# A change to a kernel

A Trainium2 kernel in raw Bass. Each change is traced through the code before it is run; then its result is given, and at the end why.

## The inputs

From the reference program:

~~~python
kernel_name = 'mk_cond_resid_d4_seqx_r4_8ca259'
~~~

The reference program's inputs, by name, type and shape:

~~~text
x: float32 [64, 64, 512]
itok_B_0_3: int32 [64]
itok_B_0_6: int32 [64]
itok_B_0_7: int32 [64]
itok_B_1_198: int32 [64]
L0_cond_W_base: float32 [512, 512]
L0_cond_Wt: float32 [512, 512]
L0_cond_A: float32 [4, 16, 512]
L0_cond_B_w: float32 [4, 512, 16]
L0_cond_Wp: float32 [512, 512]
L0_cond_scaling: float32 [4]
L1_cond_W: float32 [512, 512]
L1_cond_A: float32 [8, 16, 512]
L1_cond_Bm: float32 [8, 512, 16]
L1_cond_scalings: float32 [8]
L2_cond_weights: float32 [8, 64, 64]
L3_cond_weights: float32 [200, 64, 64]
~~~

## The kernel

This version passes the check below. Parts that the changes do not touch are left out, as marked.

~~~python
from contextlib import ExitStack
import concourse.bass as bass
from concourse import mybir
ALU = mybir.AluOpType
ACT = mybir.ActivationFunctionType
F32 = mybir.dt.float32
F32R = mybir.dt.float32r
I32 = mybir.dt.int32
PART = 128
BATCH = 64
SEQ = 64
D = 512
RANK = 16
E0 = 4
E1 = 8
E2 = 8
E3 = 200
KC = D // PART
PAIRS = BATCH * SEQ // PART
QUAD = 4
QUADS = PAIRS // QUAD
W3_FIRST = 12
# ... lines 23 to 25 left out
EF = E0 * E1
ZR = 4 * RANK
W2J = E2 * SEQ // PART
def wait(eng, sem, value):
    if not isinstance(value, int) or value > 0:
        eng.wait_ge(sem, value)
def build(nc, x, e0_ids, e1_ids, e2_ids, e3_ids, w_base, w_t, a0, b0, w_p, s0, w1, a1, b1, s1, w2, w3, out):
    ctx = ExitStack()
    with ctx:
        def sb(name, shape, dt=F32, of=ctx):
            return of.enter_context(nc.sbuf_tensor(name, shape, dt))
        def sem(name):
            return ctx.enter_context(nc.semaphore(name))
        v_table = nc.dram_tensor("v_table", [EF * RANK + R1, D], F32, kind="Internal").ap()
# ... lines 40 to 43 left out
        ids_row = sb("ids_row", [1, 4, BATCH], I32)
        ids_f = sb("ids_f", [1, 4, BATCH], F32R)
        ones_row = sb("ones_row", [1, PART], F32R)
# ... lines 47 to 63 left out
        g01 = sb("g01", [PART, 2, KC, D], F32R)
# ... lines 65 to 69 left out
        v_sel = sb("v_sel", [PART, 2, D])
        o_sb = sb("o_sb", [PART, QUAD, D])
# ... lines 72 to 75 left out
        yy = [sb(f"yy{u}", [PART, KC, 2, PART], F32R) for u in range(QUAD)]
# ... lines 77 to 108 left out
        y_ps = ctx.enter_context(nc.psum_tensor("y_ps", [PART, QUAD, D], F32))
        o_ps = [ctx.enter_context(nc.psum_tensor(f"o_ps{n}", [PART, D], F32)) for n in range(QUAD)]
        bank = [y_ps[:, 0, :], y_ps[:, 1, :], y_ps[:, 2, :], o_ps[2][:, :],
                o_ps[0][:, :], o_ps[1][:, :], y_ps[:, 3, :], o_ps[3][:, :]]
        ones_set = sem("ones_set")
        ident_set = sem("ident_set")
        ident2_set = sem("ident2_set")
        ids_in, ids_f_set = sem("ids_in"), sem("ids_f_set")
        ids_spread, ids_set = sem("ids_spread"), sem("ids_set")
        a1_in = sem("a1_in")
        w1_in = [sem(f"w1_in{k}") for k in range(KC)]
# ... lines 120 to 136 left out
        x_in = [sem(f"x_in{h}") for h in range(2)]
        y_done, yh_set, yl_set = sem("y_done"), sem("yh_set"), sem("yl_set")
        yf_set = sem("yf_set")
        u_placed = sem("u_placed")
        z_done, z_set = sem("z_done"), sem("z_set")
        v_in = sem("v_in")
        v_done = sem("v_done")
        o_done, o_set, o_set_dve = sem("o_done"), sem("o_set"), sem("o_set_dve")
        o_out = [sem(f"o_out{h}") for h in range(2)]
        x_rows = x.rearrange("(n b) s d -> n (b s) d", b=2).rearrange("n p d -> p n d")
        out_rows = out.rearrange("(n b) s d -> n (b s) d", b=2).rearrange("n p d -> p n d")
        w3_flat = w3.rearrange("e c d -> (e c) d")
        ORDER = {"g1_0": 0, "g1_0d": 2, "g1_1": 1, "g1_2": 2, "g1_3": 6, "wpT_0": 0, "wpT_1": 1, "wpT_2": 2, "wpT_3": 6,
                 "a1T": 0, "a0T": 2, "w2T": 1, "vu": 6, "vuT": 0, "gu1T": 2, "v1": 1, "cross": 6,
                 "gu1": 2, "v0g1": 6,
                 "g01_0": 4, "g01_1": 5, "v_0": 1, "v_1": 2, "v_2": 0, "v_3": 6, "g01_2": 3, "g01_3": 7}
        ACT_STEPS = ["g1_0", "g1_0d", "g1_1", "wb_high_1", "g1_2", "g1_3", "wpT_0", "wb_high_2", "wpT_2", "a1T", "wb_high_3",
                     "vu", "v0T", "gu1T", "v1", "vuT", "gu1", "v0g1", "v0g1_both",
                     "g01_0", "g01_1", "g01_2", "g01_3"]
        DVE_STEPS = ["wb_high_0", "wb_high_0d", "wb_low_0", "g1_0", "g1_0d", "g1_1", "wb_low_1", "g1_2", "g1_3",
                     "wpT_1", "wb_low_2", "wpT_3", "a0T", "a1T", "w2T_0", "w2T", "wb_low_3",
                     "vuT", "cross_lows", "cross", "cross_even", "cross_odd", "v0g1",
                     "v_2", "v_1", "v_3", "v_0",
                     "g01_0", "g01_1", "g01_2", "g01_3"]
        ACT_DONE = {name: n + 1 for n, name in enumerate(ACT_STEPS)}
        DVE_DONE = {name: n + 1 for n, name in enumerate(DVE_STEPS)}
        place = {name: n for n, name in enumerate(ORDER)}
        def y_of(u):
            at = D // 2 * (u % 2)
            return y_ps[:, u // 2 * 2:u // 2 * 2 + 2, at:at + D // 2].rearrange("p b (k t) -> p b k t", k=KC)
        p_bank = y_ps[:, 1, 0:QUAD * SEQ]
        def y_count(i, u):
            return u + 1 if isinstance(i, int) and i == 0 else QUAD * i + (u + 2) % QUAD + 1
        def z_rows(u, b):
            at = SEQ // 2 * (2 * (u % 2) + (b + u // 2) % 2)
            return slice(at, at + SEQ // 2)
        def bank_of(name):
            return bank[ORDER[name]]
        block = ctx.enter_context(nc.Block())
        @block.sync
        def _(sp):
            w1_rows = w1.rearrange("(c p) (k d) -> p k c d", p=PART, d=PART)
            wb_rows = w_base.rearrange("(c p) d -> p c d", p=PART)
            wp_rows = w_p.rearrange("(c p) d -> p c d", p=PART)
            def load_wb(k):
                sp.dma_start(wb_sb[:, k, :], wb_rows[:, k, :]).then_inc(wb_in[k], 16)
            for k in range(KC):
                sp.dma_start(w1_sb[:, k, :, :], w1_rows[:, k, :, :]).then_inc(w1_in[k], 16)
                if k < 2:
                    load_wb(k)
            for h in range(2):
                sp.dma_start(wp_sb[:, 2 * h:2 * h + 2, :], wp_rows[:, 2 * h:2 * h + 2, :]).then_inc(wp_in[h], 16)
            load_wb(2)
            sp.dma_start(a1_sb[:, :], a1.rearrange("f r d -> (f r) d")).then_inc(a1_in, 16)
            sp.dma_start(a0_sb[:, :], a0.rearrange("e r d -> (e r) d")).then_inc(a0_in, 16)
            sp.dma_start(w2_sb[:, :, :], w2.rearrange("e (a j) d -> (e a) j d", j=W2J)).then_inc(w2_in, 16)
            sp.dma_start(s0_sb[:, :], s0.partition_broadcast(PART)).then_inc(b0_in, 16)
            sp.dma_start(b0_sb[:, :, :, :], b0.rearrange("e (p s) r -> p e s r", s=KC)).then_inc(b0_in, 16)
            sp.dma_start(wt_sb[:, :, :], w_t.rearrange("(c p) d -> p c d", p=PART)).then_inc(wt_in, 16)
            load_wb(3)
            sp.dma_start(s1_sb[:, :], s1.partition_broadcast(PART)).then_inc(b1_in, 16)
            sp.dma_start(b1_sb[:, :, :, :], b1.rearrange("e (p s) r -> p e s r", s=KC)).then_inc(b1_in, 16)
            def load(i, h):
                if isinstance(i, int) and i < 2:
                    wait(sp, y_done, 2 * i * (h + 1))
                else:
                    wait(sp, y_done, QUAD * (i - 1) + QUAD - 2 * h)
                sp.dma_start(x_raw[:, 2 * h:2 * h + 2, :],
                             x_rows[:, bass.ds(QUAD * i + 2 * h, 2), :]).then_inc(x_in[h], 16)
            def store_last(u):
                if u % 2 == 1 and u < QUAD - 1:
                    sp.wait_ge(o_set_dve, 2 * (QUADS - 1) + 1)
                else:
                    sp.wait_ge(o_set, 2 * (QUADS - 1) + (u + 1) // 2 + 1)
                sp.dma_start(out_rows[:, PAIRS - QUAD + u, :], o_sb[:, u, :]).then_inc(o_out[u // 2], 16)
            def store(i, h):
                sp.wait_ge(o_set, 2 * i + h + 1)
                sp.wait_ge(o_set_dve, 2 * i + h + 1)
                sp.dma_start(out_rows[:, bass.ds(QUAD * i + 2 * h, 2), :],
                             o_sb[:, 2 * h:2 * h + 2, :]).then_inc(o_out[h], 16)
            for h in range(2):
                load(0, h)
            sp.wait_ge(setup_act, ACT_DONE["v1"])
            sp.dma_start(v_table[EF * RANK:, :], v1[:, :]).then_inc(table_out, 16)
            load(1, 0)
            for g in (2, 1, 3, 0):
                sp.wait_ge(setup_dve, DVE_DONE[f"v_{g}"])
                sp.dma_start(v_table[PART * g:PART * g + PART, :], v_tab[:, g, :]).then_inc(table_out, 16)
            load(1, 1)
            sp.wait_ge(v_in, 32)
            for h in (1, 0):
                load(2, h)
            store(0, 0)
            def turn(i, more=True):
                store(i - 1, 1)
                if more:
                    for h in (1, 0):
                        load(i + 2, h)
                store(i, 0)
            with sp.Fori(1, QUADS - 2) as i:
                turn(i)
            turn(QUADS - 2, more=False)
            store(QUADS - 2, 1)
            for u in range(QUAD):
                store_last(u)
            for h in range(2):
                sp.wait_ge(o_out[h], 16 * (QUADS - 1) + 32)
        @block.gpsimd
        def _(pool):
            nc.gpsimd.memset(ident[:, :], 0.0).then_inc(ones_set, 1)
            nc.gpsimd.iota(lane[:, :], pattern=[[0, PAIRS]], base=0, channel_multiplier=1).then_inc(iota_set, 1)
            nc.gpsimd.memset(owner[:, :], 1.0).then_inc(ones_set, 1)
            pool.wait_ge(ones_set, 2)
            nc.gpsimd.affine_select(out=ident[:, :], in_=ident[:, :], compare_op=ALU.not_equal, fill=1.0,
                                    base=0, pattern=[[-1, PART]], channel_multiplier=1).then_inc(ident_set, 1)
            nc.gpsimd.affine_select(out=owner[:, :], in_=owner[:, :], compare_op=ALU.is_ge, fill=0.0,
                                    base=0, pattern=[[-RANK, E1]], channel_multiplier=1).then_inc(ones_set, 1)
            pool.wait_ge(ones_set, 3)
            nc.gpsimd.affine_select(out=owner[:, :], in_=owner[:, :], compare_op=ALU.is_ge, fill=0.0,
                                    base=RANK - 1, pattern=[[RANK, E1]], channel_multiplier=-1).then_inc(ident_set, 1)
            def gather_w3(pairs):
                for j in pairs:
                    pool.indirect_dma_start(
                        out=w3_all[:, j, :], out_offset=None, in_=w3_flat,
                        in_offset=bass.IndirectOffsetOnAxis(ap=w3_rows[:, j:j + 1], axis=0)
                    ).then_inc(w3_in[min(j // QUAD, 2)] if j < W3_FIRST else w3_more, 16)
            def fetch_v(i):
                wait(pool, v_done, 2 * QUAD * i)
                for h in range(2):
                    pool.indirect_dma_start(
                        out=v_sel[:, h, :], out_offset=None, in_=v_table,
                        in_offset=bass.IndirectOffsetOnAxis(ap=v_rows[:, h, i:i + 1], axis=0)
                    ).then_inc(v_in, 16)
            def place_u(i, h):
                code = pool.value_load(ef_code2[0:1, bass.ds(QUAD // 2 * i + h, 1)], min_val=0, max_val=(E0 * E1) ** 4 - 1)
                for u in range(2):
                    for b in range(2):
                        at = 5 * (2 * u + b)
                        for part, e in ((0, (code >> at) & (E0 - 1)), (1, ((code >> (at + 2)) & (E1 - 1)) + E0)):
                            nc.gpsimd.tensor_copy(
                                u_sel[2 * h + u][:, :, b, RANK * part:RANK * part + RANK],
                                u_tab[:, :, bass.ds(e, 1), :].rearrange("p k a r -> p k (a r)")
                            ).then_inc(u_placed, 1)
            def plus_wb(k):
                pool.wait_ge(wb_in[k], 16)
                blk = wb_sb[:, k, PART * k:PART * k + PART]
                nc.gpsimd.tensor_tensor(blk, blk, ident[:, :], ALU.add).then_inc(wb_plus, 1)
# ... lines 284 to 300 left out
            def gather_turn(i):
                first = W3_FIRST + W3_TURN * i
                if first < PAIRS:
                    wait(pool, w3_more, 16 * W3_TURN * i)
                    gather_w3(range(first, first + W3_TURN))
# ... lines 306 to 323 left out
        def _(act):
            for n, t in enumerate((e0_ids, e1_ids, e2_ids, e3_ids)):
                act.dma_start(ids_row[:, n, :], t.partition_broadcast(1)).then_inc(ids_in, 16)
            def read(name, dst, src):
                act.wait_ge(setup_ps, place[name] + 1)
                nc.scalar.activation(dst, src, ACT.Copy).then_inc(setup_act, 1)
            def high(dst, src):
                nc.scalar.activation(dst, src, ACT.Copy).then_inc(setup_act, 1)
            def high_wb(k):
                act.wait_ge(wb_plus, k + 1)
                high(wb[:, 0, k, :], wb_sb[:, k, :])
            def read_g1(k):
                read(f"g1_{k}", g1[:, 0, k, :], bank_of(f"g1_{k}"))
# ... lines 337 to 351 left out
            read("v1", v1[:, :].rearrange("p (n s) -> p s n", s=KC),
                 bank_of("v1").rearrange("p (s n) -> p s n", s=KC))
            act.wait_ge(setup_dve, DVE_DONE["vuT"])
            read("vuT", u_tab[:, :, 0:E0, :].rearrange("p k e r -> p k (e r)"), vuT[:, :, 1, :])
            read("gu1", u_tab[:, :, E0:, :].rearrange("p k f r -> p k (f r)"),
                 bank_of("gu1").rearrange("p (k r) -> p k r", k=KC))
            def high_y(i, u):
                act.wait_ge(yf_set, y_count(i, u))
                wait(act, o_done, QUAD * (i - 1) + u + 1)
                nc.scalar.activation(yy[u][:, :, 0, :], y_all[u][:, :, :], ACT.Copy).then_inc(yh_set, 1)
            def copy_p(i):
                act.wait_ge(p_done, 2 * QUAD * (i + 1))
                wait(act, y_done, QUAD * i)
                nc.scalar.activation(p_now[:, :, :], p_bank.rearrange("p (n d) -> p n d", d=SEQ),
                                     ACT.Copy).then_inc(p_set, 1)
            def copy_half_z(h):
                act.wait_ge(z_done, h + 1)
                nc.scalar.activation(z[:, h, :], y_ps[:, 0, SEQ * h:SEQ * h + SEQ], ACT.Copy).then_inc(z_set, 1)
            def copy_z(i, bank):
                act.wait_ge(z_done, i + 2)
                act.wait_ge(v_done, 2 * QUAD * i)
                nc.scalar.activation(z[:, :, :], bank[:, 0:2 * SEQ].rearrange("p (h t) -> p h t", h=2),
                                     ACT.Copy).then_inc(z_set, 1)
            def copy_out(i, u, by=None):
                if by is None:
                    act.wait_ge(o_done, QUAD * i + u + 1)
                else:
                    act.wait_ge(v_done, by)
                wait(act, o_out[u // 2], 16 * i)
                nc.scalar.activation(o_sb[:, u, :], o_ps[u][:, :], ACT.Copy).then_inc(o_set, 1)
            def turn(i, more=True):
                if more:
                    copy_p(i + 1)
                high_y(i, 3)
                copy_z(i, o_ps[0] if more else y_ps[:, 0, :])
                if more:
                    high_y(i + 1, 0)
                    copy_out(i, 0)
                    high_y(i + 1, 1)
                    copy_out(i, 2)
                    high_y(i + 1, 2)
            copy_p(0)
            read("v0g1", v0g1_low[:, :], bank_of("v0g1")[R0:, :])
            act.wait_ge(setup_dve, DVE_DONE["v0g1"])
            high(v0g1[R0:, :], v0g1[0:R0, :])
            def read_g01(k):
                read(f"g01_{k}", g01[:, 0, k, :], bank_of(f"g01_{k}"))
            high_y(0, 0)
            for k in range(2):
                read_g01(k)
            high_y(0, 1)
            for k in range(2, KC):
                read_g01(k)
            copy_half_z(0)
            copy_p(1)
            for u in range(2, QUAD):
                high_y(0, u)
            copy_half_z(1)
            for u in range(3):
                high_y(1, u)
            for u in (0, 2):
                copy_out(0, u, by=2 * QUAD)
            with act.Fori(1, QUADS - 1) as i:
                turn(i)
            turn(QUADS - 1, more=False)
            copy_out(QUADS - 1, 0, by=2 * QUAD * QUADS)
            copy_out(QUADS - 1, 2)
            act.wait_ge(o_done, PAIRS)
            act.wait_ge(o_out[1], 16 * (QUADS - 1))
            nc.scalar.activation(o_sb[:, QUAD - 1, :], o_ps[QUAD - 1][:, :], ACT.Copy).then_inc(o_set, 1)
        @block.vector
        def _(dve):
            def link(ins):
                steps[0] += 1
                ins.then_inc(code_step, 1)
                dve.wait_ge(code_step, steps[0])
            steps = [0]
            def find_w3_rows():
                dve.wait_ge(iota_set, 1)
                for b in range(2):
                    half = slice(SEQ * b, SEQ * b + SEQ)
                    link(nc.vector.tensor_scalar(lane64[half, :], lane[half, :], float(-SEQ * b), None, ALU.add))
                    last = nc.vector.scalar_tensor_tensor(
                        out=w3_rows[half, :], in0=ids[half, 3, :].rearrange("p (j b) -> p b j", b=2)[:, b],
                        scalar=float(SEQ), in1=lane64[half, :], op0=ALU.mult, op1=ALU.add)
                    if b == 0:
                        link(last)
                last.then_inc(rows_set, 1)
            def find_row_shift():
                dve.wait_ge(iota_set, 1)
                even = owner[:, :].rearrange("p (j two) -> p two j", two=2)[:, 0]
                link(nc.vector.tensor_tensor(is_e2[:, :], even[:, 0:2], even[:, 2:4], ALU.add))
                link(nc.vector.tensor_tensor(is_e[:, :], is_e2[:, 0:1], is_e2[:, 1:2], ALU.add))
                for g in range(4):
                    rows = slice(2 * RANK * g, 2 * RANK * g + 2 * RANK)
                    link(nc.vector.scalar_tensor_tensor(
                        out=row_shift[rows, :], in0=is_e[rows, :], scalar=float(RANK - EF * RANK), in1=lane[rows, 0:1],
                        op0=ALU.mult, op1=ALU.add))
                    link(nc.vector.tensor_scalar(row_shift[rows, :], row_shift[rows, :],
                                                 float(EF * RANK - RANK - 2 * RANK * g), None, ALU.add))
            def find_v_rows():
# ... lines 453 to 455 left out
                link(nc.vector.tensor_tensor(ef_ids[:, 1, :], ef_ids[:, 0, :],
                                             is_e[:, :].to_broadcast([PART, BATCH]), ALU.mult))
                link(nc.vector.tensor_tensor(ef_ids[:, 2, :], ef_ids[:, 1, :], ids[:, 1, :], ALU.add))
                for g in range(4):
                    rows = slice(2 * RANK * g, 2 * RANK * g + 2 * RANK)
                    step = 5 - 2 * (g % 2)
                    pick = ef_ids[rows, 2, :].rearrange("p (i c) -> p c i", i=QUADS)[:, g:g + step + 1:step]
                    nc.vector.scalar_tensor_tensor(
                        out=v_rows[rows, :, :], in0=pick, scalar=float(RANK),
                        in1=row_shift[rows, :].unsqueeze(2).to_broadcast([2 * RANK, 2, QUADS]),
                        op0=ALU.mult, op1=ALU.add).then_inc(v_rows_set, 1)
            def scale(n, b_in, b_sb, b_by, s_sb):
                dve.wait_ge(b_in, 32)
                nc.vector.tensor_tensor(b_by[:, :, :, :].rearrange("p s e r -> p e s r"), b_sb[:, :, :, :],
                                        s_sb[:, :].unsqueeze(2).unsqueeze(3).to_broadcast([PART, n, KC, RANK]),
                                        ALU.mult).then_inc(b_scaled, 1)
            def read(name, dst, src, in1, op):
                dve.wait_ge(setup_ps, place[name] + 1)
                nc.vector.tensor_tensor(dst, src, in1, op).then_inc(setup_dve, 1)
            def low(dst, src, high, ready):
                dve.wait_ge(setup_act, ACT_DONE[ready])
                nc.vector.tensor_tensor(dst, src, high.bitcast(F32), ALU.subtract).then_inc(setup_dve, 1)
            def read_low(name, dst, src, high):
                dve.wait_ge(setup_act, ACT_DONE[name])
                read(name, dst, src, high.bitcast(F32), ALU.subtract)
            def low_wb(k):
                if k == 0:
                    dve.wait_ge(setup_dve, DVE_DONE["wb_high_0d"])
                    nc.vector.tensor_tensor(wb[:, 1, 0, :], wb_sb[:, 0, :], wb[:, 0, 0, :].bitcast(F32),
                                            ALU.subtract).then_inc(setup_dve, 1)
                else:
                    low(wb[:, 1, k, :], wb_sb[:, k, :], wb[:, 0, k, :], f"wb_high_{k}")
            def low_g1(k):
                read_low(f"g1_{k}", g1[:, 1, k, :], bank_of(f"g1_{k}"), g1[:, 0, k, :])
            link(nc.vector.memset(one[:, :], 1.0))
            nc.vector.tensor_copy(ones_row[:, :], one[:, :]).then_inc(ids_f_set, 1)
            dve.wait_ge(ident_set, 2)
            for b in range(2):
                half = slice(SEQ * b, SEQ * b + SEQ)
                nc.vector.tensor_copy(ident2[half, :], ident[half, half]).then_inc(ident2_set, 1)
            find_row_shift()
            dve.wait_ge(wb_in[0], 16)
            nc.vector.tensor_copy(wb[:, 0, 0, PART:], wb_sb[:, 0, PART:]).then_inc(setup_dve, 1)
            dve.wait_ge(wb_plus, 1)
            nc.vector.tensor_copy(wb[:, 0, 0, 0:PART], wb_sb[:, 0, 0:PART]).then_inc(setup_dve, 1)
            low_wb(0)
            read_low("g1_0", g1[:, 1, 0, PART:], bank_of("g1_0")[:, PART:], g1[:, 0, 0, PART:])
            read_low("g1_0d", g1[:, 1, 0, 0:PART], bank_of("g1_0d")[:, 0:PART], g1[:, 0, 0, 0:PART])
            dve.wait_ge(ids_in, 64)
            nc.vector.tensor_copy(ids_f[:, :, :], ids_row[:, :, :]).then_inc(ids_f_set, 1)
            low_g1(1)
            low_wb(1)
            dve.wait_ge(ids_spread, 1)
            nc.vector.tensor_copy(ids[:, :, :].rearrange("p n b -> p (n b)"), y_ps[:, 3, 0:4 * BATCH]).then_inc(ids_set, 1)
            dve.wait_ge(ids_set, 1)
            find_w3_rows()
            low_g1(2)
            link(nc.vector.scalar_tensor_tensor(out=code_part[:, 0, :], in0=ids_row[:, 1, :], scalar=float(E0),
                                                in1=ids_row[:, 0, :], op0=ALU.mult, op1=ALU.add))
            ef = code_part[:, 0, :].rearrange("p (j b) -> p b j", b=2)
            link(nc.vector.scalar_tensor_tensor(out=ef_code[:, :], in0=ef[:, 1], scalar=float(E0 * E1),
                                                in1=ef[:, 0], op0=ALU.mult, op1=ALU.add))
            ef2 = ef_code[:, :].rearrange("p (j b) -> p b j", b=2)
            link(nc.vector.scalar_tensor_tensor(out=ef_code2[:, :], in0=ef2[:, 1], scalar=float((E0 * E1) ** 2),
                                                in1=ef2[:, 0], op0=ALU.mult, op1=ALU.add))
            src, step_of = ids_row[:, 2, :], float(E2)
            for to in (code_part[:, 1, 0:BATCH // 2], code_part[:, 2, 0:BATCH // 4], g_code[:, :]):
                two = src.rearrange("p (j b) -> p b j", b=2)
                last = nc.vector.scalar_tensor_tensor(out=to, in0=two[:, 1], scalar=step_of, in1=two[:, 0],
                                                      op0=ALU.mult, op1=ALU.add)
                src, step_of = to, step_of * step_of
                if to.shape[1] > QUADS:
                    link(last)
            last.then_inc(code_set, 1)
            low_g1(3)
            def copy(name, dst, src):
                dve.wait_ge(setup_ps, place[name] + 1)
                nc.vector.tensor_copy(dst, src).then_inc(setup_dve, 1)
# ... lines 534 to 545 left out
            def copy_y(i, u):
                dve.wait_ge(y_done, QUAD * i + (QUAD if (u >= 2) == (isinstance(i, int) and i == 0) else 2))
                wait(dve, z_done, u // 2 + 1 if isinstance(i, int) and i == 1 else i + 1 if not isinstance(i, int) or i > 1 else 0)
                wait(dve, yl_set, QUAD * (i - 1) + u + 1)
                nc.vector.tensor_copy(y_all[u][:, :, :].rearrange("p k (b t) -> p b k t", b=2),
                                      y_of(u)).then_inc(yf_set, 1)
            def low_y(i, u):
                dve.wait_ge(yh_set, QUAD * i + u + 1)
                wait(dve, o_done, QUAD * (i - 1) + u + 1)
                nc.vector.tensor_tensor(yy[u][:, :, 1, :], y_all[u][:, :, :],
                                        yy[u][:, :, 0, :].bitcast(F32), ALU.subtract).then_inc(yl_set, 1)
            def add_w3(i, to=w3_now):
                if isinstance(i, int) and i < 3:
                    dve.wait_ge(w3_in[i], 16 * QUAD if i < 2 else 16 * (W3_FIRST - 2 * QUAD))
                else:
                    dve.wait_ge(w3_more, 16 * W3_TURN * (i - 2))
                if to is w3_now:
                    wait(dve, p_done, 2 * QUAD * i)
                nc.vector.tensor_tensor(to[:, :, :], w3_all[:, bass.ds(QUAD * i, QUAD), :], ident2[:, :].unsqueeze(1).to_broadcast([PART, QUAD, SEQ]),
                                        ALU.add).then_inc(w3_plus, 1)
            def load_g(i):
                return dve.value_load(g_code[0:1, bass.ds(i, 1)], min_val=0, max_val=E2 ** (2 * QUAD) - 1)
            def place_w2(i, to=w2_sel, code=None, pairs=range(QUAD)):
                if to is w2_sel:
                    wait(dve, p_done, 2 * QUAD * i)
                if code is None:
                    code = load_g(i)
                for u in pairs:
                    for b in range(2):
                        g = (code >> (3 * (2 * u + b))) & (E2 - 1)
                        rows = slice(SEQ * b, SEQ * b + SEQ)
                        nc.vector.tensor_copy(to[rows, u, :],
                                              w2T[rows, bass.ds(g, 1), :].rearrange("p a c -> p (a c)")
                                              ).then_inc(w2_placed, 1)
            def copy_out(i, u, by=None):
                if by is None:
                    dve.wait_ge(o_done, QUAD * i + u + 1)
                else:
                    dve.wait_ge(v_done, by)
                wait(dve, o_out[u // 2], 16 * i)
                nc.vector.tensor_copy(o_sb[:, u, :], o_ps[u][:, :]).then_inc(o_set_dve, 1)
            def turn(i, ahead=True, more=True):
                copy_out(i - 1, 3)
                low_y(i, 3)
                if more:
                    for u in (2, 3, 0, 1):
                        copy_y(i + 1, u)
                if ahead:
                    place_w2(i + 2)
                    add_w3(i + 2)
                if more:
                    low_y(i + 1, 0)
                    copy_out(i, 1)
                    low_y(i + 1, 1)
                    low_y(i + 1, 2)
# ... lines 601 to 631 left out
            def low_g01(t):
                read_low(f"g01_{t}", g01[:, 1, t, :], bank_of(f"g01_{t}"), g01[:, 0, t, :])
            for k in range(KC):
                low_g01(k)
            low_y(0, 1)
            for u in range(2, QUAD):
                copy_y(0, u)
            for u in range(2, QUAD):
                low_y(0, u)
            place_w2(2)
            for u in (2, 3, 0, 1):
                copy_y(1, u)
            add_w3(2)
            for u in range(3):
                low_y(1, u)
            copy_out(0, 1, by=2 * QUAD)
            with dve.Fori(1, QUADS - 2) as i:
                turn(i)
            turn(QUADS - 2, ahead=False)
            turn(QUADS - 1, ahead=False, more=False)
            copy_out(QUADS - 1, 1)
        @block.tensor
        def _(pe):
            def free_bank(name):
                last = None
                for before in list(ORDER)[:place[name]]:
                    if ORDER[before] == ORDER[name]:
                        last = before
                if last in ACT_DONE:
                    pe.wait_ge(setup_act, ACT_DONE[last])
                if last in DVE_DONE:
                    pe.wait_ge(setup_dve, DVE_DONE[last])
            def mm(dst, lhsT, rhs, start, stop):
                return nc.tensor.matmul(dst, lhsT, rhs, start=start, stop=stop)
            def gu1T_part(chunks):
                for k in chunks:
                    for a, b in ((0, 0), (0, 1), (1, 0)):
                        last = mm(bank_of("gu1T"), a1T[:, a, k, :], wb[:, b, k, :],
                                  k == 0 and a == b == 0, k == KC - 1 and a == 1)
                return last
            def flip(name, src, chunks, rows=PART):
                for k in range(chunks):
                    last = nc.tensor.transpose(bank_of(name)[:, rows * k:rows * k + rows],
                                               src[:, PART * k:PART * k + PART], ident[0:rows, 0:rows])
                last.then_inc(setup_ps, 1)
            def g01_part(k, t, parts):
                for a, b in parts:
                    last = mm(bank_of(f"g01_{t}"), wb[:, a, k, PART * t:PART * t + PART], g1[:, b, k, :],
                              k == 0 and a == b == 0, k == KC - 1 and a == 1)
                return last
            def g01_high():
                pe.wait_ge(setup_act, ACT_DONE["g1_0d"])
                pe.wait_ge(setup_dve, DVE_DONE["wb_high_0"])
                for t in (1, 2, 3, 0):
                    if t == 0:
                        pe.wait_ge(setup_dve, DVE_DONE["wb_high_0d"])
                    g01_part(0, t, ((0, 0),))
            def g01_step(k, blocks=range(KC)):
                pe.wait_ge(setup_dve, max(DVE_DONE["g1_0d" if k == 0 else f"g1_{k}"], DVE_DONE[f"wb_low_{k}"]))
                for t in blocks:
                    last = g01_part(k, t, ((0, 1), (1, 0)) if k == 0 else ((0, 0), (0, 1), (1, 0)))
                    if k == KC - 1:
                        last.then_inc(setup_ps, 1)
            def keep_warm(count):
                for _ in range(count):
                    nc.tensor.transpose(o_ps[3][:, 0:PART], ident[:, :], ident[:, :])
            pe.wait_ge(ident_set, 1)
            keep_warm(9)
            def flip_w1(k):
                pe.wait_ge(w1_plus, k + 1)
                for c in range(KC):
                    last = nc.tensor.transpose(bank_of(f"g1_{k}")[:, PART * c:PART * c + PART],
                                               w1_sb[:, k, c, :], ident[:, :])
                last.then_inc(setup_ps, 1)
            pe.wait_ge(w1_in[0], 16)
            for c in range(1, KC):
                last = nc.tensor.transpose(bank_of("g1_0")[:, PART * c:PART * c + PART], w1_sb[:, 0, c, :], ident[:, :])
            last.then_inc(setup_ps, 1)
            pe.wait_ge(w1_plus, 1)
            nc.tensor.transpose(bank_of("g1_0d")[:, 0:PART], w1_sb[:, 0, 0, :], ident[:, :]).then_inc(setup_ps, 1)
            keep_warm(3)
            g01_high()
            flip_w1(1)
            g01_step(0)
            pe.wait_ge(ids_f_set, 2)
            mm(y_ps[:, 3, 0:4 * BATCH], ones_row[:, :], ids_f[:, :, :].rearrange("p n b -> p (n b)"),
               True, True).then_inc(ids_spread, 1)
            flip_w1(2)
            g01_step(1)
            pe.wait_ge(ids_set, 1)
            flip_w1(3)
            for s in range(KC):
                free_bank(f"wpT_{s}")
                for h in range(2):
                    pe.wait_ge(wp_in[h], 16)
                    for o in range(2 * h, 2 * h + 2):
                        last = nc.tensor.transpose(bank_of(f"wpT_{s}")[:, PART * o:PART * o + PART],
                                                   wp_sb[:, o, s::KC], ident[:, :])
                last.then_inc(setup_ps, 1)
            pe.wait_ge(a1_in, 16)
            free_bank("a1T")
            flip("a1T", a1_sb, KC)
            pe.wait_ge(a0_in, 16)
            free_bank("a0T")
            flip("a0T", a0_sb, KC, R0)
            pe.wait_ge(w2_in, 16)
            free_bank("w2T")
            for n in range(W2J):
# ... lines 740 to 748 left out
            for s in range(KC):
                mm(bank_of("vu")[0:R0, :], b0_now[:, s, :, :].rearrange("p e r -> p (e r)"), wpT[:, s, :],
                   s == 0, s == KC - 1)
                last = mm(bank_of("vu")[R0:, :], a0T[:, s, :], wt_sb[:, s, :], s == 0, s == KC - 1)
            last.then_inc(setup_ps, 1)
            free_bank("gu1T")
# ... lines 755 to 769 left out
            for k in range(KC):
                both = (0, v0T[:, k, :, :].rearrange("p h r -> p (h r)"), 2 * R0)
                high = (1, v0T[:, k, 0, :], R0)
                for a, rhs, n in ((high, both) if k == KC - 1 else (both, high)):
                    last = mm(bank_of("cross")[:, 0:n], a1T[:, a, k, :], rhs, k == 0 and a == 0, k == KC - 1 and a == 0)
            last.then_inc(setup_ps, 1)
            free_bank("gu1")
            pe.wait_ge(setup_act, ACT_DONE["gu1T"])
            flip("gu1", gu1T, KC)
            def token_ready(i):
                pe.wait_ge(w2_placed, 2 * QUAD * (i + 1))
                pe.wait_ge(w3_plus, i + 1)
            def token_mix(i):
                w2_of, w3_of = (w2_next, w3_next) if isinstance(i, int) and i == 1 else (w2_sel, w3_now)
                for u in range(QUAD):
                    for b in range(2):
                        rows = slice(SEQ * b, SEQ * b + SEQ)
                        mm(p_bank[rows, SEQ * u:SEQ * u + SEQ], w2_of[rows, u, :], w3_of[rows, u, :],
                           True, True).then_inc(p_done, 1)
            def mix_ready(i, h):
                pe.wait_ge(x_in[h], 16 * (i + 1))
                pe.wait_ge(p_set, i + 1)
            def mix(h):
                for u in range(2 * h, 2 * h + 2):
                    for k in range(KC):
                        for half in range(2):
                            to = slice(SEQ * half, SEQ * half + SEQ)
                            col = D // 2 * (u % 2) + SEQ * k
                            d = PART * k + SEQ * half
                            for b in range(2):
                                rows = slice(SEQ * b, SEQ * b + SEQ)
                                last = mm(y_ps[to, 2 * h + b, col:col + SEQ], x_raw[rows, u, d:d + SEQ], p_now[rows, u, :],
                                          True, True)
                    last.then_inc(y_done, 1)
            def apply(i, u, first=False, behind_v=False, ready=None):
                pe.wait_ge(yl_set, QUAD * i + u + 1)
                for k in range(KC):
                    if first:
                        pe.wait_ge(setup_dve, DVE_DONE[f"g01_{k}"])
                    mm(o_ps[u][:, :], yy[u][:, k, 0, :], g01[:, 0, k, :], k == 0 and not behind_v, False)
                    mm(o_ps[u][:, :], yy[u][:, k, 0, :], g01[:, 1, k, :], False, False)
                    if k == KC - 1 and ready is not None:
                        ready()
                    last = mm(o_ps[u][:, :], yy[u][:, k, 1, :], g01[:, 0, k, :], False, behind_v and k == KC - 1)
                last.then_inc(o_done, 1)
            def v_ready(i):
                pe.wait_ge(z_set, i + 2)
                pe.wait_ge(v_in, 16 * 2 * (i + 1))
                wait(pe, o_set, 2 * i)
                wait(pe, o_set_dve, 2 * i)
            def add_v(opened):
                for u in range(QUAD):
                    for b in range(2):
                        rows, to = z_rows(u, b), slice(SEQ * b, SEQ * b + SEQ)
                        mm(o_ps[u][to, :], z[rows, u // 2, :], v_sel[rows, u // 2, :],
                           u >= opened, u < opened).then_inc(v_done, 1)
            def place_ready(i):
                pe.wait_ge(u_placed, 4 * QUAD * (i + 1))
            def next_ready(i):
                pe.wait_ge(yf_set, QUAD * i + QUAD)
                token_ready(i + 1)
            def reduce(bank, h, ready=None):
                for k in range(KC):
                    if k == KC - 1 and ready is not None:
                        ready()
                    for u in range(2 * h, 2 * h + 2):
                        for b in range(2):
                            done = mm(bank[z_rows(u, b), SEQ * h:SEQ * h + SEQ], u_sel[u][:, k, b, :],
                                      y_all[u][:, k, SEQ * b:SEQ * b + SEQ], k == 0, k == KC - 1)
                return done
            def turn(i, ready=None):
                token_mix(i + 1)
                place_ready(i)
                for h in range(2):
                    pe.wait_ge(x_in[h], 16 * (i + 2))
                pe.wait_ge(o_set, 2 * i - 1)
                reduce(o_ps[0], 0)
                reduce(o_ps[0], 1, lambda: pe.wait_ge(p_set, i + 2)).then_inc(z_done, 1)
                mix(1)
                mix(0)
                v_ready(i)
                add_v(0)
                for u in range(QUAD):
                    apply(i, u, behind_v=True, ready=ready if u == QUAD - 1 else None)
            pe.wait_ge(setup_act, ACT_DONE["v1"])
            token_ready(0)
# ... lines 856 to 858 left out
            for k in range(KC):
                both = (0, v0T[:, k, :, :].rearrange("p h r -> p (h r)"), PART)
                high = (1, v0T[:, k, 0, :], R0)
                for b, lhsT, n in ((high, both) if k == KC - 1 else (both, high)):
                    last = mm(bank_of("v0g1")[0:n, :], lhsT, g1[:, b, k, :], k == 0 and b == 0, k == KC - 1 and b == 0)
            last.then_inc(setup_ps, 1)
            pe.wait_ge(setup_act, ACT_DONE["gu1"])
# ... lines 866 to 872 left out
            for g in range(E1 // 2):
                rows = slice(2 * RANK * g, 2 * RANK * g + 2 * RANK)
                mm(bank_of(f"v_{g}"), cross[rows, :, :].rearrange("p f r -> p (f r)"), v1[rows, :],
                   True, True).then_inc(setup_ps, 1)
            g01_step(3, range(2, KC))
            pe.wait_ge(u_placed, 4 * 2)
            pe.wait_ge(setup_dve, DVE_DONE["v_2"])
            reduce(y_ps[:, 0, :], 0).then_inc(z_done, 1)
            mix_ready(0, 1)
            pe.wait_ge(setup_dve, DVE_DONE["v_3"])
# ... lines 883 to 886 left out
            for u in range(2):
                apply(0, u, first=True)
            pe.wait_ge(yf_set, QUAD)
            place_ready(0)
            pe.wait_ge(z_set, 1)
            reduce(y_ps[:, 0, :], 1).then_inc(z_done, 1)
            mix_ready(1, 1)
            mix(1)
            mix_ready(1, 0)
            pe.wait_ge(z_set, 2)
            mix(0)
            apply(0, 2, first=True)
            v_ready(0)
            add_v(3)
            apply(0, 3, behind_v=True, ready=lambda: next_ready(1))
            with pe.Fori(1, QUADS - 2) as i:
                turn(i, lambda: next_ready(i + 1))
            turn(QUADS - 2)
            pe.wait_ge(yf_set, QUAD * QUADS)
            place_ready(QUADS - 1)
            reduce(y_ps[:, 0, :], 0)
            reduce(y_ps[:, 0, :], 1).then_inc(z_done, 1)
            pe.wait_ge(o_set, 2 * (QUADS - 1))
            apply(QUADS - 1, 0)
            v_ready(QUADS - 1)
            add_v(1)
            for u in range(1, QUAD):
                apply(QUADS - 1, u, behind_v=True)
_INS = ['x', 'itok_B_0_3', 'itok_B_0_6', 'itok_B_0_7', 'itok_B_1_198',
        'L0_cond_W_base', 'L0_cond_Wt', 'L0_cond_A', 'L0_cond_B_w', 'L0_cond_Wp', 'L0_cond_scaling',
        'L1_cond_W', 'L1_cond_A', 'L1_cond_Bm', 'L1_cond_scalings', 'L2_cond_weights', 'L3_cond_weights']
def kernel(**inputs):
    import numpy as _np
    import concourse.bacc as _bacc
    from concourse import mybir as _mybir
    from concourse.bass_utils import run_bass_kernel_spmd as _run
    nc = _bacc.Bacc("TRN2", target_bir_lowering=False, num_devices=1)
    arrays, args = {}, []
    for name in _INS:
        a = _np.ascontiguousarray(inputs[name])
        arrays[f"in_{name}_dram"] = a
        args.append(nc.dram_tensor(f"in_{name}_dram", a.shape, _mybir.dt.from_np(a.dtype), kind="ExternalInput").ap())
    args.append(nc.dram_tensor("out_dram", (BATCH, SEQ, D), F32, kind="ExternalOutput").ap())
    build(nc, *args)
    r = _run(nc, [arrays], core_ids=[0])
    return r.results[0]["out_dram"]
~~~

## The check

Each version is built for the chip and then run in the instruction-level simulator with its race detector on. The run must end, and the outputs must be finite and agree with the reference within bounds. A version can fail by a data race, a semaphore race, a deadlock, NaN or inf, wrong values, a read of memory that it has not written, or a refusal by the build. The simulator fills memory that was never written with NaN and refuses most reads of bytes that still belong to an earlier tile. The race detector takes semaphore waits and drains, with what follows from them, as order. Queue order serves between TensorE's matmuls and transposes, except in the row-tile case below; on another engine it does not order a compute instruction's write after an earlier compute instruction's read, whatever the distance. It also counts as data races, when nothing orders them, two engines on one PSUM bank and 32-partition quadrant, reads included; two matmuls from different row tiles of one tiling mode into one bank and quadrant; and two Pool instructions in which different Q7 cores both read or both write the same 16 partitions, the cores being counted from each operand's start partition. A wait on an engine's compute instruction covers its earlier compute instructions. Most reads of SBUF or PSUM bytes last written under another tensor's name are refused, padding included.

## Change 1, to the kernel above

~~~diff
--- before.py
+++ after.py
@@ -165,6 +165,7 @@
             at = D // 2 * (u % 2)
             return y_ps[:, u // 2 * 2:u // 2 * 2 + 2, at:at + D // 2].rearrange("p b (k t) -> p b k t", k=KC)
         p_bank = y_ps[:, 1, 0:QUAD * SEQ]
+        last_halves = (o_ps[QUAD - 1][:, 0:D // 2], y_ps[:, 2, 0:D // 2])
         def y_count(i, u):
             return u + 1 if isinstance(i, int) and i == 0 else QUAD * i + (u + 2) % QUAD + 1
         def z_rows(u, b):
@@ -237,10 +238,17 @@
                 turn(i)
             turn(QUADS - 2, more=False)
             store(QUADS - 2, 1)
-            for u in range(QUAD):
+            for u in range(QUAD - 1):
                 store_last(u)
+            for half in range(2):
+                if half == 0:
+                    sp.wait_ge(o_set_dve, 2 * QUADS)
+                else:
+                    sp.wait_ge(o_set, 2 * QUADS + 1)
+                to = slice(D // 2 * half, D // 2 * half + D // 2)
+                sp.dma_start(out_rows[:, PAIRS - 1, to], o_sb[:, QUAD - 1, to]).then_inc(o_out[1], 16)
             for h in range(2):
-                sp.wait_ge(o_out[h], 16 * (QUADS - 1) + 32)
+                sp.wait_ge(o_out[h], 16 * (QUADS - 1) + 32 + 16 * h)
         @block.gpsimd
         def _(pool):
             nc.gpsimd.memset(ident[:, :], 0.0).then_inc(ones_set, 1)
@@ -416,9 +424,9 @@
             turn(QUADS - 1, more=False)
             copy_out(QUADS - 1, 0, by=2 * QUAD * QUADS)
             copy_out(QUADS - 1, 2)
-            act.wait_ge(o_done, PAIRS)
+            act.wait_ge(o_done, PAIRS + 1)
             act.wait_ge(o_out[1], 16 * (QUADS - 1))
-            nc.scalar.activation(o_sb[:, QUAD - 1, :], o_ps[QUAD - 1][:, :], ACT.Copy).then_inc(o_set, 1)
+            nc.scalar.activation(o_sb[:, QUAD - 1, D // 2:], last_halves[1], ACT.Copy).then_inc(o_set, 1)
         @block.vector
         def _(dve):
             def link(ins):
@@ -494,6 +502,8 @@
                 half = slice(SEQ * b, SEQ * b + SEQ)
                 nc.vector.tensor_copy(ident2[half, :], ident[half, half]).then_inc(ident2_set, 1)
             find_row_shift()
+            dve.wait_ge(ids_in, 64)
+            nc.vector.tensor_copy(ids_f[:, :, :], ids_row[:, :, :]).then_inc(ids_f_set, 1)
             dve.wait_ge(wb_in[0], 16)
             nc.vector.tensor_copy(wb[:, 0, 0, PART:], wb_sb[:, 0, PART:]).then_inc(setup_dve, 1)
             dve.wait_ge(wb_plus, 1)
@@ -501,8 +511,6 @@
             low_wb(0)
             read_low("g1_0", g1[:, 1, 0, PART:], bank_of("g1_0")[:, PART:], g1[:, 0, 0, PART:])
             read_low("g1_0d", g1[:, 1, 0, 0:PART], bank_of("g1_0d")[:, 0:PART], g1[:, 0, 0, 0:PART])
-            dve.wait_ge(ids_in, 64)
-            nc.vector.tensor_copy(ids_f[:, :, :], ids_row[:, :, :]).then_inc(ids_f_set, 1)
             low_g1(1)
             low_wb(1)
             dve.wait_ge(ids_spread, 1)
@@ -650,6 +658,9 @@
             turn(QUADS - 2, ahead=False)
             turn(QUADS - 1, ahead=False, more=False)
             copy_out(QUADS - 1, 1)
+            dve.wait_ge(o_done, PAIRS)
+            dve.wait_ge(o_out[1], 16 * (QUADS - 1))
+            nc.vector.tensor_copy(o_sb[:, QUAD - 1, 0:D // 2], last_halves[0]).then_inc(o_set_dve, 1)
         @block.tensor
         def _(pe):
             def free_bank(name):
@@ -709,13 +720,13 @@
             last.then_inc(setup_ps, 1)
             pe.wait_ge(w1_plus, 1)
             nc.tensor.transpose(bank_of("g1_0d")[:, 0:PART], w1_sb[:, 0, 0, :], ident[:, :]).then_inc(setup_ps, 1)
-            keep_warm(3)
+            pe.wait_ge(ids_f_set, 2)
+            mm(y_ps[:, 3, 0:4 * BATCH], ones_row[:, :], ids_f[:, :, :].rearrange("p n b -> p (n b)"),
+               True, True).then_inc(ids_spread, 1)
+            keep_warm(1)
             g01_high()
             flip_w1(1)
             g01_step(0)
-            pe.wait_ge(ids_f_set, 2)
-            mm(y_ps[:, 3, 0:4 * BATCH], ones_row[:, :], ids_f[:, :, :].rearrange("p n b -> p (n b)"),
-               True, True).then_inc(ids_spread, 1)
             flip_w1(2)
             g01_step(1)
             pe.wait_ge(ids_set, 1)
@@ -817,10 +828,14 @@
                 pe.wait_ge(v_in, 16 * 2 * (i + 1))
                 wait(pe, o_set, 2 * i)
                 wait(pe, o_set_dve, 2 * i)
-            def add_v(opened):
+            def add_v(opened, whole=QUAD):
                 for u in range(QUAD):
                     for b in range(2):
                         rows, to = z_rows(u, b), slice(SEQ * b, SEQ * b + SEQ)
+                        if u >= whole:
+                            mm(last_halves[0][to, :], z[rows, u // 2, :], v_sel[rows, u // 2, 0:D // 2], True, False)
+                            mm(last_halves[1][to, :], z[rows, u // 2, :], v_sel[rows, u // 2, D // 2:], True, False).then_inc(v_done, 1)
+                            continue
                         mm(o_ps[u][to, :], z[rows, u // 2, :], v_sel[rows, u // 2, :],
                            u >= opened, u < opened).then_inc(v_done, 1)
             def place_ready(i):
@@ -909,9 +924,17 @@
             pe.wait_ge(o_set, 2 * (QUADS - 1))
             apply(QUADS - 1, 0)
             v_ready(QUADS - 1)
-            add_v(1)
-            for u in range(1, QUAD):
+            add_v(1, whole=QUAD - 1)
+            for u in range(1, QUAD - 1):
                 apply(QUADS - 1, u, behind_v=True)
+            pe.wait_ge(yl_set, PAIRS)
+            for half in range(2):
+                to = slice(D // 2 * half, D // 2 * half + D // 2)
+                for k in range(KC):
+                    for a, g in ((0, 0), (0, 1), (1, 0)):
+                        last = mm(last_halves[half], yy[QUAD - 1][:, k, a, :], g01[:, g, k, to],
+                                  False, k == KC - 1 and a == 1)
+                last.then_inc(o_done, 1)
 _INS = ['x', 'itok_B_0_3', 'itok_B_0_6', 'itok_B_0_7', 'itok_B_1_198',
         'L0_cond_W_base', 'L0_cond_Wt', 'L0_cond_A', 'L0_cond_B_w', 'L0_cond_Wp', 'L0_cond_scaling',
         'L1_cond_W', 'L1_cond_A', 'L1_cond_Bm', 'L1_cond_scalings', 'L2_cond_weights', 'L3_cond_weights']
~~~

### Trace

1. Hunks in order.
   - `last_halves` names `o_ps[3][:, 0:256]` and `y_ps[:, 2, 0:256]`.
   - SP: stores u=0..2, then two half-row stores on `o_out[1]`, with a larger final wait for h=1.
   - ACT: the last copy waits `o_done` 33 and moves `y_ps` bank 2 into `o_sb[:, 3, 256:]`.
   - DVE: the `ids_f` copy moves ahead of the `wb` work. A final copy of `o_ps[3][:, 0:256]` is added, incrementing `o_set_dve`.
   - PE: the ids broadcast matmul moves ahead of `g01_high`, and `keep_warm(3)` becomes `keep_warm(1)`.
   - PE: `add_v` gains `whole`, and the last quad's u=3 product is split into halves.

2. Constants: PAIRS = 32, QUADS = 8, QUAD = 4. PSUM holds `y_ps` (4 banks) and `o_ps` (4 tensors of one bank), so the two halves lie in different banks. Each half is 256 fp32 = 1 KiB, inside one 2 KiB bank.

3. Is `y_ps` bank 2 free when `add_v(1, whole=3)` writes it? Its last writer is `mix(1)` in `turn(6)`, the y of quad 7, where `2 * h + b` = 2 for h=1, b=0. Its readers are `copy_y(7, u)` for u = 2, 3 on DVE. PE passes `pe.wait_ge(yf_set, QUAD * QUADS)` = 32, which is every `copy_y`, before the reduce and long before `add_v`. ACT reads bank 1 in `copy_p` and bank 0 in `copy_z(7, y_ps[:, 0, :])`, never bank 2. The bank is free.

4. Row tiles. `z_rows(3, b)`: b=0 gives 32*(2+1) = 96, b=1 gives 32*2 = 64. Outputs go to partitions 0:64 and 64:128. In each half the two row tiles therefore touch different quadrants. The earlier `mix` writes in bank 2 used 64-row operands and are covered by `v_ready`: `z_set` 9 follows `z_done` 9, which PE issued after `mix`. The later accumulating matmuls use all 128 rows, hence no two row tiles of one mode meet in a quadrant.

5. Do the `has_written` bits survive? The Trainium skill's PSUM page says a first matmul clears the whole bank on the quadrants that it writes. For u=3, b=0 clears quadrants 0-1 and b=1 clears 2-3, in each of two banks, once apiece. Each sets its own 256 columns. The final loop uses start False and adds onto exactly those columns: `o_ps[3]` 0:256 and `y_ps` bank 2 0:256. No first matmul comes between, since `apply(7, 1)` and `apply(7, 2)` go to `o_ps[1]` and `o_ps[2]` with `behind_v=True`. Stop comes at k=3, a=1.

6. Values. Half 1 takes `v_sel[rows, 1, 256:]` and `g01[:, g, k, 256:512]`, and is stored to columns 256:512. Terms (0,0), (0,1), (1,0) equal the three in `apply`. Inputs: `yl_set` 32 is what `apply(7, 3)` waited for. `g01` was complete at quad 0.

7. `v_done`: u=3 increments once per b, on the second matmul, giving 8 per quad and 64 in all. `copy_out(7, 0, by=64)` is met after both additions to `o_ps[0]`. The count closes.

8. `o_done`: 28 after quad 6, then 29, 30, 31 for u=0..2, 32 for half 0 and 33 for half 1. DVE waits 32, ACT waits 33. At 32 PE may still write half 1, but that is bank 2 of `y_ps` while DVE reads `o_ps[3]`. ACT reads bank 2 only after 33. No engines share a bank.

9. `o_set_dve`: `copy_out(0, 1)` is 1, `copy_out(6, 3)` in `turn(7)` is 14, `copy_out(7, 1)` is 15, the new copy 16 = `2 * QUADS`. `o_set`: 14 after quad 6, then 15, 16 and 17 = `2 * QUADS + 1`. The SP waits name the right copies; `store_last` for u=0, 1, 2 waits 15, 15 and 16 respectively.

10. Can DVE's new `o_out[1]` wait for 112 be met by the wrong increments? Stores 0..6 give 112. The u=2 store adds to it, but is issued only after `o_set` 16, whose ACT copy itself waited for 112. The half-row stores come later still. So 112 always means the seven stores, and `o_sb[:, 3, :]` is free of `store(6, 1)`. ACT's half has the same wait, and DVE's earlier write of slot 3 is ahead of that store through `o_set_dve` 14. Final sums: h=0 112+32 = 144; h=1 112+16*3 = 160, matching `32 + 16 * h`.

11. May the two last writers of `o_sb[:, 3, :]` overlap? DVE has columns 0:256, ACT 256:512. Each store reads only its own half after its own wait.

12. Setup: does PE waiting `ids_f_set` 2 before `g01_high` close a cycle? DVE reaches the `ids_f` copy through `ident_set` 2 and `iota_set` from Pool, and `ids_in` 64 from ACT's DMAs at the head of its queue. `find_row_shift` has no PE wait, so no cycle forms. `ones_row` is increment 1 and `ids_f` increment 2, both DVE in order.

13. Is `y_ps[:, 3, 0:256]` kept until DVE reads it? It is `bank` index 6. Between the matmul and `pe.wait_ge(ids_set, 1)` PE writes o_ps[3] (`keep_warm`), indexes 4, 5, 3, 7 (g01), 1 (g1_1) and 2 (g1_2). Index 6 is first reused by `flip_w1(3)`, after `ids_set`. Before the moved matmul nothing writes index 6.

14. Did the moved PE wait protect `flip_w1(2)`, which overwrites index 2 holding g1_0d? `g01_high` waits ACT's g1_0d read, and `g01_step(0)` waits `max(DVE_DONE["g1_0d"], DVE_DONE["wb_low_0"])` = 5, DVE's read. Both stay. `keep_warm(1)` writes `o_ps[3]` before the first matmul of g01_3 there, in order and with full rows.

15. DVE's `ids_spread` wait now covers less PE work. Only `ids`, `lane64` and `w3_rows` are written before `low_g1(2)`, which waits for `flip_w1(2)`, after `g01_step(0)`. The later `ids_row` reads remain behind `ids_in`. Part of the allocations is left out; the printed names show no sharing.

16. Forecast: the riskiest new access is the start write into `y_ps` bank 2 in `add_v`. It is closed by `pe.wait_ge(yf_set, QUAD * QUADS)`. No fault was found; a pass is expected.

Verdict before the run: it passes the check (chance of passing: 91 in 100).

### Result

The version passed the check. It also gave the right result on a Trainium2 chip.

## Why change 1 passed

A near version deadlocked:

~~~text
DeadlockException: Deadlock detected!
simulate(): machine quiescent with 5 timeline(s) still parked — deadlock:
  The program has branches, so an instruction said to be still to come may never run.
  Core 0: ACT is stuck at I-2177 (EventSemaphore, just before kernel.py:389): v_done (Sem153) is 62 and must be >= 64. Everything found on this core that adds to it has run; PE I-3876 (Matmult, kernel.py:676) is the last in program order.
  Core 0: DVE is stuck at I-3942 (EventSemaphore, just after kernel.py:663): barrier_Pool_Activation_PE_DVE_SP_release (Sem97) is 0 and must be >= 1. PL I-3947 (EventSemaphore) would add 4, but comes 1 instruction after I-3946, where PL is stuck.
[cut]
~~~

From that version to this one:

~~~diff
--- before.py
+++ after.py
@@ -835,5 +835,5 @@
                         if u >= whole:
                             mm(last_halves[0][to, :], z[rows, u // 2, :], v_sel[rows, u // 2, 0:D // 2], True, False)
-                            mm(last_halves[1][to, :], z[rows, u // 2, :], v_sel[rows, u // 2, D // 2:], True, False)
+                            mm(last_halves[1][to, :], z[rows, u // 2, :], v_sel[rows, u // 2, D // 2:], True, False).then_inc(v_done, 1)
                             continue
                         mm(o_ps[u][to, :], z[rows, u // 2, :], v_sel[rows, u // 2, :],
~~~

The easiest place to break is the count of `v_done`. `add_v(1, whole=QUAD - 1)` replaces each u=3 matmul by two and leaves through `continue`, so the shared `.then_inc(v_done, 1)` below is skipped. The second half's matmul carries its own `.then_inc(v_done, 1)`. Seven earlier quads give 8 each, 56. In the last quad u=0..2 give 6 and u=3 gives 2: 64, which ACT's `copy_out(QUADS - 1, 0, by=2 * QUAD * QUADS)` needs.

The near version lacks only that increment. Its message shows ACT stuck with `v_done` at 62, needing 64, and every incrementing instruction already run. DVE at the barrier is a consequence.

The other risk is the accumulation in `y_ps` bank 2. PE passes `pe.wait_ge(yf_set, QUAD * QUADS)`, 32, so all `copy_y` reads are over. By the Trainium skill's PSUM page a first matmul clears the written bits of the bank on its quadrants. b=0 and b=1 write different quadrants, and no start matmul follows in either bank. The output copies wait for `o_done` 32 on DVE and 33 on ACT.

The deciding rule, that a wait needs its full count, comes from the code and the message.

The trace in hindsight. The forecast was right. Step 7 decided it: one increment per b gives 64, the very count that the near version misses by 2. Steps 3 to 5 and 8 to 10 close the bank, written-bit and output-store risks; their counts (`yf_set` 32, `o_done` 33, `o_set_dve` 16, `o_set` 17, `o_out` 144 and 160) recount correctly.

Step 3 is false in "never bank 2": ACT reads `y_ps` bank 2 during setup (`bank_of("gu1")`, index 2) and in the new last copy from `last_halves[1]`. The true fact is that ACT does not read it between `copy_y` of quad 7 and the `add_v` write, and the new copy waits for `o_done` 33.

The pass settles, for the simulator, step 15's doubt about left-out allocations.

To carry over. When a change splits one matmul into several and leaves the loop body by `continue`, recount the semaphore that the skipped line incremented, up to the last waiter's total. When a new accumulation borrows a PSUM bank, also find the wait that covers its last readers.
